# A change to a kernel

A Trainium2 kernel in Tile for eight cores. Each change is traced through the code before it is run; then its result is given, and at the end why.

## The inputs

From the reference program:

~~~python
kernel_name = 'mk_vit_tower_d1_tok_img768_r4_baa32f'
~~~

The reference program's inputs, by name, type and shape, before any split over the cores:

~~~text
x: bfloat16 [128, 3, 64, 64]
L0_tok_W: bfloat16 [192, 768]
L0_tok_b: bfloat16 [192]
L0_attn_W_attn: bfloat16 [192, 576]
L0_attn_b_attn: bfloat16 [576]
L0_attn_W_proj: bfloat16 [192, 192]
L0_attn_b_proj: bfloat16 [192]
L0_ffn_norm_scale: bfloat16 [192]
L0_ffn_gate_w: bfloat16 [16, 192]
L0_ffn_gate_b: bfloat16 [16]
L0_ffn_mlp1_w: bfloat16 [16, 768, 192]
L0_ffn_mlp1_b: bfloat16 [16, 768]
L0_ffn_mlp2_w: bfloat16 [16, 192, 384]
L0_ffn_mlp2_b: bfloat16 [16, 192]
~~~

## The kernel

This version passes the check below.

~~~python
import math
from contextlib import ExitStack
import numpy as np
import ml_dtypes
from concourse import mybir
from concourse.masks import make_identity
ACT = mybir.ActivationFunctionType
ALU = mybir.AluOpType
F32 = mybir.dt.float32
BF = mybir.dt.bfloat16
AX = mybir.AxisListType
NH, HD, T, C, E = 12, 16, 16, 192, 16
EPS = 1e-5
ALPHA = 1.702
SHIFT = 0.25
SILU_SET = "silu_and_others"
GLU_CAP = ALPHA * 7.0 / (1.0 + math.exp(-ALPHA * 7.0))
PR1 = 15.0
PRE1 = 1.55
POST0 = 1.0
EMB1 = 0.5
READY1 = 0.0
def input_shard_spec():
    ranks = ("core_a", "core_b", "hbm")
    return {
        "x": (ranks, None, None, None),
        "L0_ffn_mlp1_w": (ranks, None, None),
        "L0_ffn_mlp1_b": (ranks, None),
        "L0_ffn_mlp2_w": (ranks, None, None),
    }
def _bf16_constants():
    parts = {}
    sel = np.zeros((128, 128), np.float32)
    for p in range(128):
        sel[p, (p // 16) * 16:(p // 16) * 16 + 16] = 1.0
    parts["bd"] = sel
    qm = np.zeros((128, 96), np.float32)
    for p in range(96):
        qm[p, (p // 16) * 16:(p // 16) * 16 + 16] = 1.0
    parts["qm"] = qm
    cl = np.zeros((128, 96), np.float32)
    cr = np.zeros((128, 16), np.float32)
    for j in range(16):
        cl[j, j::16] = 1.0
        cr[j, j + 1:] = -1e30
    parts["cl"] = cl
    parts["cr"] = cr
    inv = 1.0 / 10000.0 ** (np.arange(0, HD, 2, dtype=np.float32) / HD)
    fr = np.arange(T, dtype=np.float32)[:, None] * inv[None, :]
    sin = np.repeat(np.sin(fr), 2, axis=-1)
    sin[:, 0::2] *= -1.0
    st = np.zeros((128, 2, 16), np.float32)
    for p in range(96):
        st[p, 0] = sin[:, p % 16] * 0.25
        st[p, 1] = sin[:, p % 16]
    parts["sin"] = st.reshape(128, 32)
    offs, cols, o = {}, [], 0
    for k, v in parts.items():
        offs[k] = (o, o + v.shape[1])
        o += v.shape[1]
        cols.append(v)
    cos = _cos_table().view(np.uint16)
    offs["cos"] = (o, o + cos.shape[1])
    return offs, np.concatenate([np.concatenate(cols, axis=1).astype(ml_dtypes.bfloat16).view(np.uint16), cos], axis=1)
def _cos_table():
    inv = 1.0 / 10000.0 ** (np.arange(0, HD, 2, dtype=np.float32) / HD)
    fr = np.arange(T, dtype=np.float32)[:, None] * inv[None, :]
    cos = np.repeat(np.cos(fr), 2, axis=-1)
    ct = np.zeros((128, 2, 16), np.float32)
    for p in range(96):
        ct[p, 0] = cos[:, p % 16] * 0.25
        ct[p, 1] = cos[:, p % 16]
    return ct.reshape(128, 32).astype(np.float32)
class Bank:
    def __init__(self, make, prev, cls=None):
        self.make, self.prev, self.ops, self.tile, self.cls, self.tag, self.left = make, prev, [], None, cls, None, 0
    def get(self):
        if self.tile is None:
            self.tile = self.make() if self.cls is None else self.make(self.tag)
        return self.tile
class Plan:
    LAT = 0.2
    def __init__(self):
        self.ops, self.last, self.wr, self.rd = [], {}, {}, {}
        self.xn, self.proj = [], []
        self.tags, self.limits, self.widen, self.dbanks = (), {}, None, {}
        self.fillers, self.warm, self.warm_at, self.cols = [], True, 5.0, {}
    def rot(self, tag, make):
        prev = self.last.get(tag)
        b = Bank(make, prev)
        self.last[tag] = b
        return b
    def dyn(self, cls, make):
        return Bank(make, None, cls)
    def op(self, eng, dur, fn, r=(), w=(), pr=0.0, ready=0.0, after=(), cols=None):
        i = len(self.ops)
        if cols is not None:
            self.cols[i] = cols
        deps = set(after)
        for k in r:
            deps.update(self.wr.get(k, ()))
            self.rd.setdefault(k, []).append(i)
        for k in w:
            deps.update(self.rd.get(k, ()))
            deps.update(self.wr.get(k, ()))
            self.wr.setdefault(k, []).append(i)
        for k in list(r) + list(w):
            b = k[0] if isinstance(k, tuple) else k
            if isinstance(b, Bank):
                if b.prev is not None:
                    deps.update(b.prev.ops)
                b.ops.append(i)
                if b.cls is not None and b not in self.dbanks.setdefault(i, []):
                    self.dbanks[i].append(b)
                    b.left += 1
        deps.discard(i)
        self.ops.append((eng, dur, fn, sorted(deps), pr, ready))
        return i
    def run(self):
        n = len(self.ops)
        users = [[] for _ in range(n)]
        left = [0] * n
        rt = [o[5] for o in self.ops]
        for i, o in enumerate(self.ops):
            left[i] = len(o[3])
            for d in o[3]:
                users[d].append(i)
        free, cand, order, fin, win = {}, {}, [], {}, []
        tag_free, held = {t: 0.0 for t in self.tags}, {}
        def begin(i):
            t = rt[i]
            for b in self.dbanks.get(i, ()):
                if b.tag is None:
                    if not tag_free or held.get(b.cls, 0) >= self.limits.get(b.cls, 99):
                        return 1e9
                    t = max(t, min(tag_free.values()))
            return t
        for i in range(n):
            if not left[i]:
                cand.setdefault(self.ops[i][0], []).append(i)
        for _ in range(n):
            best = None
            for e, lst in cand.items():
                if not lst:
                    continue
                f = free.get(e, 0.0)
                bt = {i: max(f, begin(i)) for i in lst}
                s0 = min(bt.values())
                if s0 > 1e8:
                    continue
                now = [i for i in lst if bt[i] <= s0 + 1e-9]
                c = min(now, key=lambda i: (self.ops[i][4], i))
                st = bt[c]
                for i in lst:
                    if self.ops[i][4] < self.ops[c][4] and bt[i] < st + 0.75 * self.ops[c][1]:
                        c, st = i, bt[i]
                if best is None or st < best[0]:
                    best = (st, e, c)
            assert best is not None, [(e, len(l)) for e, l in cand.items()]
            st, e, c = best
            cand[e].remove(c)
            for b in self.dbanks.get(c, ()):
                if b.tag is None:
                    b.tag = min(tag_free, key=tag_free.get)
                    del tag_free[b.tag]
                    held[b.cls] = held.get(b.cls, 0) + 1
            if c == self.widen:
                self.limits = {}
            dur = self.ops[c][1]
            if e == "PE":
                if self.warm and st > self.warm_at and self.ops[c][4] < 19:
                    dur *= 0.58
                f0 = free.get(e, 0.3)
                gap = st - f0
                per = 0.11 if st < self.warm_at else 0.066
                if self.ops[c][4] >= 19:
                    gap -= 0.22
                k = int((gap - 0.02) / per) if gap > 0.1 else 0
                win = [x for x in win if x[0] > st - 3.0]
                if sum(x[1] for x in win) + 128 * k < 3600 and st > 3.0:
                    k += 3
                for fn, first, last, lat in self.fillers:
                    if k and c != last and (0.0 if first is None else fin.get(first, 1e9)) + lat <= f0 + 1e-6 and last not in fin:
                        order.append((f0, (fn, k)))
                        win.append((st, 128 * k))
                        if f0 + k * per > st:
                            st = f0 + k * per
                        break
                win.append((st, self.cols.get(c, 300 * dur)))
            end = st + dur
            for b in self.dbanks.get(c, ()):
                b.left -= 1
                if not b.left:
                    tag_free[b.tag] = max([end] + [fin[i] for i in b.ops if i in fin]) + self.LAT
                    held[b.cls] -= 1
            fin[c] = end
            free[e] = end
            order.append((st, c))
            for u in users[c]:
                same = self.ops[u][0] == e
                lat = (0.13 if e == "DVE" else 0.06 if e == "ACT" else 0.0) if same else self.LAT
                rt[u] = max(rt[u], end + lat)
                left[u] -= 1
                if not left[u]:
                    cand.setdefault(self.ops[u][0], []).append(u)
        for _, c in order:
            if isinstance(c, tuple):
                c[0](c[1])
            else:
                self.ops[c][2]()
def kernel(tc, ins, outs):
    nc = tc.nc
    out = outs[0]
    offs, cb = _bf16_constants()
    cb_d = nc.inline_tensor(cb, name="cb")
    ET = mybir.EngineType
    with (
        tc.sbuf_pool(name="const", bufs=1) as cp,
        tc.sbuf_pool(name="act", bufs=1) as ap,
        tc.sbuf_pool(name="moe", bufs=1) as mp,
        tc.psum_pool(name="ps", bufs=1) as pp,
        ExitStack() as stack,
    ):
        W1 = cp.tile([128, 3, 8, 2, 384], BF, name="W1")
        W2 = cp.tile([128, 2, 8, 576], BF, name="W2")
        og = [cp.tile([64, 8, 384], BF, name=f"og{u}") for u in range(2)]
        stack.enter_context(tc.manual_schedule(engines={ET.PE, ET.Activation, ET.DVE, ET.Pool, ET.SP}))
        cc = stack.enter_context(tc.collective(
            replica_groups=[list(range(8))], shared_outs=[W1[:, :, :, j, :] for j in range(2)] + [W2[:], og[0][:], og[1][:]], sems=6))
        P = Plan()
        V, A_, G, T_ = nc.vector, nc.scalar, nc.gpsimd, nc.tensor
        def bank(tag, shape, dt=F32):
            if tag.startswith("acc"):
                return P.rot(tag, lambda: pp.tile(shape, dt, name="ps_" + tag, tag=tag))
            return P.dyn(tag, lambda t: pp.tile(shape, dt, name="ps_" + t, tag=t))
        def ring(nm, n, bufs, shape, dt=BF):
            tag = f"{nm}{n % bufs}"
            return P.rot(tag, lambda: mp.tile(shape, dt, name=tag, tag=tag))
        act = lambda n: 0.055 + n / 1200
        dvp = lambda n: 0.065 + n / 960
        dv2 = lambda n: 0.07 + n / 1920
        dv4 = lambda n: 0.065 + n / 3840
        pool2 = lambda n: 0.05 + n / 460
        x_sb = [cp.tile([96, 2, 512], BF, name=f"x_sb{u}") for u in range(2)]
        cbt = cp.tile([128, cb.shape[1]], mybir.dt.uint16, name="cbt")
        wk = cp.tile([96, 2, 768], BF, name="wk")
        ident = cp.tile([128, 128], BF, name="ident")
        tokb = cp.tile([1, 192], BF, name="tokb")
        w1n = cp.tile([128, 2, 6, 192], BF, name="w1n")
        w2n = cp.tile([96, 2, 2, 384], BF, name="w2n")
        wat = cp.tile([97, 2, 576], BF, name="wat")
        wpr = cp.tile([97, 2, 192], BF, name="wpr")
        gwn = cp.tile([16, 192], BF, name="gwn")
        nsr = cp.tile([1, 192], BF, name="nsr")
        gT = cp.tile([128, 3, 16], BF, name="gT")
        gs = cp.tile([128, 3, 16], F32, name="gs")
        gbr = cp.tile([128, 16], BF, name="gbr")
        b1n = cp.tile([128, 2, 6], BF, name="b1n")
        b4 = cp.tile([128, 2, 6], BF, name="b4")
        lb = cp.tile([128, 128], BF, name="lb")
        msh = cp.tile([128, 128], BF, name="msh")
        inv = cp.tile([128, 384], BF, name="inv")
        sel = cp.tile([128, 128], BF, name="sel")
        b4x = [cp.tile([128, 6, 64], BF, name=f"b4x{j}") for j in range(2)]
        vB = [cp.tile([128, 384], F32, name=f"vB{j}") for j in range(2)]
        b2 = cp.tile([128, 192], BF, name="b2")
        ones = cp.tile([128, 128], BF, name="ones")
        eps1 = cp.tile([128, 1], F32, name="eps1")
        eps2 = cp.tile([128, 1], F32, name="eps2")
        nhalf = cp.tile([128, 1], F32, name="nhalf")
        xnT = [cp.tile([97, 2, 128], BF, name=f"xnT{u}") for u in range(2)]
        yT = [cp.tile([97, 2, 128], BF, name=f"yT{u}") for u in range(2)]
        tT = [cp.tile([128, 3, 128], BF, name=f"tT{u}") for u in range(2)]
        vaug = [cp.tile([128, NH, 17], BF, name=f"vaug{u}") for u in range(2)]
        pat = [cp.tile([128, 6, 128], BF, name=f"pat{u}") for u in range(2)]
        xr = [cp.tile([96, 2, 4, 128], BF, name=f"xr{u}") for u in range(2)]
        wkT = cp.tile([128, 6, 192], BF, name="wkT")
        wrot = cp.tile([97, 2, 384], BF, name="wrot")
        nsc = cp.tile([128, 3], F32, name="nsc")
        m1 = cp.tile([128, 2, 3, 384], BF, name="m1")
        m2 = cp.tile([128, 2, 576], BF, name="m2")
        K = {k: cbt[:, a:b].bitcast(F32 if k == "cos" else BF) for k, (a, b) in offs.items()}
        cosT = K["cos"].rearrange("p (a t) -> p a t", a=2)
        sinT = K["sin"].rearrange("p (a t) -> p a t", a=2)
        rows = (96, 97)
        order = [2 * r + j for j in range(2) for r in range(8)]
        row = lambda name: ins[name][:].rearrange("(a c) -> a c", a=1)
        sp, aq, gq = nc.sync, nc.scalar, nc.gpsimd
        def load(key, eng, dst, src_, ready):
            P.op({id(sp): "SP", id(aq): "ACT", id(gq): "POOL"}[id(eng)], 0.01, lambda: eng.dma_start(out=dst, in_=src_), w=[key + "@"], pr=-5)
            P.op("X" + key, 0.0, lambda: None, r=[key + "@"], w=[key], ready=ready)
        for t_, k_ in ((gbr, "gTb"), (b2, "b2")):
            P.op("DVE", 0.07, lambda t_=t_: V.memset(t_[:], 0.0), w=[k_ + "@"], pr=-10)
        xs = ins["x"][:, :, :, :].rearrange("(u k b) c h w -> u k (b c h w)", u=2, k=2)
        load("x0", sp, x_sb[0][:], xs[0].rearrange("k (q f) -> q k f", f=512), 2.5)
        load("wk", aq, wk[:], ins["L0_tok_W"][:, :].rearrange("(k p) f -> p k f", p=96), 3.4)
        load("tokb", sp, tokb[:], row("L0_tok_b"), 3.6)
        load("x1", sp, x_sb[1][:], xs[1].rearrange("k (q f) -> q k f", f=512), 4.0)
        load("w1n0", aq, w1n[:, 0], ins["L0_ffn_mlp1_w"][0].rearrange("(p t) h -> p t h", p=128), 4.9)
        load("b1n", sp, b1n[:], ins["L0_ffn_mlp1_b"][:, :].rearrange("j (p t) -> p j t", p=128), 6.0)
        load("wat", sp, wat[0:96], ins["L0_attn_W_attn"][:, :].rearrange("(k p) f -> p k f", p=96), 5.7)
        load("wab", sp, wat[96:97, 1, :], row("L0_attn_b_attn"), 5.8)
        load("w2n", sp, w2n[:], ins["L0_ffn_mlp2_w"][:, :, :].rearrange("j (k p) i -> p j k i", p=96), 6.7)
        load("cbt", sp, cbt[:], cb_d[:, :], 7.2)
        load("gwn", gq, gwn[:], ins["L0_ffn_gate_w"][:, :], 7.5)
        load("nsr", gq, nsr[:], row("L0_ffn_norm_scale"), 7.5)
        load("w1n1", sp, w1n[:, 1], ins["L0_ffn_mlp1_w"][1].rearrange("(p t) h -> p t h", p=128), 8.0)
        load("wpr", sp, wpr[0:96], ins["L0_attn_W_proj"][:, :].rearrange("(k p) f -> p k f", p=96), 10.2)
        load("wpb", sp, wpr[96:97, 1, :], row("L0_attn_b_proj"), 10.5)
        load("gTb", sp, gbr[0:1, :], row("L0_ffn_gate_b"), 11.0)
        load("b2", sp, b2[0:16, :], ins["L0_ffn_mlp2_b"][:, :], 11.5)
        P.op("ACT", 1.3, lambda: nc.scalar.preload_act_table_set("natural_log_exp_and_others"), pr=-4)
        P.op("POOL", 1.0, lambda: make_identity(nc, ident[:]), w=["ident"], pr=-6)
        P.op("DVE", 0.07, lambda: V.memset(ones[:], 1.0), w=["ones"], pr=-5)
        P.op("DVE", 0.07, lambda: V.memset(eps1[:], EPS), w=["eps1"], pr=-5)
        P.op("DVE", 0.07, lambda: V.memset(eps2[:], EPS * EPS), w=["eps2"], pr=-5)
        P.op("DVE", 0.07, lambda: V.memset(nhalf[:], -0.5), w=["nhalf"], pr=-5)
        P.op("POOL", 0.1, lambda: G.memset(lb[:], 0.0), w=["lb"], pr=-5)
        for g in range(2):
            P.op("POOL", 0.1, lambda g=g: G.memset(lb[64 * g:64 * g + 64, 64 * g:64 * g + 64], -1.0), w=["lb"], pr=-5)
        P.op("POOL", 0.1, lambda: G.memset(msh[:], -SHIFT), w=["msh"], pr=-5)
        P.op("POOL", 0.3, lambda: G.memset(inv[:], 1.0 / SHIFT), w=["inv"], pr=-5)
        P.op("POOL", 0.1, lambda: G.memset(sel[:], 0.0), w=["sel"], pr=-5)
        P.op("POOL", 0.1, lambda: G.memset(sel[0:1, 64:128], 1.0), w=["sel"], pr=-5)
        for u in range(2):
            for lst, nm in ((xnT, "xnT"), (yT, "yT")):
                P.op("DVE", 0.27, lambda t_=lst[u]: V.memset(t_[96:97, :, :], 1.0), w=[f"{nm}o{u}"], pr=-4 + u)
            P.op("POOL", 0.06, lambda u=u: G.memset(vaug[u][:, :, 16:17], 1.0), w=[f"vo{u}"], pr=-5)
        wv = wk[:].rearrange("p k (s f c) -> p k s f c", s=2, c=3)
        zz = cp.tile([128, 128], BF, name="zz")
        P.op("DVE", 0.07, lambda: V.memset(zz[:], 0.0), w=["zz"], pr=-9)
        def filler(tag):
            spare = bank(tag, [128, 128])
            def fill(k):
                for _ in range(k):
                    T_.matmul(spare.get()[:], zz[:], zz[:], start=True, stop=True)
            return fill
        def side_filler(u):
            def fill(k):
                for _ in range(k):
                    T_.matmul(h[u].get()[:, 256:384], zz[:], zz[:], start=False, stop=False, skip_group_check=True)
            return fill
        fill3, fill4 = side_filler(0), side_filler(1)
        fill1 = filler("acc1")
        h = [bank(f"acc{u}", [128, 512]) for u in range(2)]
        def tok_weights(c, pr):
            ps = bank("p", [128, 2, 192], BF)
            def tr():
                for s in range(2):
                    for k in range(2):
                        T_.transpose(ps.get()[:, s, k * 96:(k + 1) * 96], wv[:, k, s, :, c], ident[0:96, 0:96])
            P.op("PE", 0.32, tr, r=["wk", "ident"], w=[ps], pr=pr)
            e, f, d = ("DVE", V.tensor_copy, dvp(384)) if c == 1 else ("ACT", A_.copy, act(384))
            P.op(e, d, lambda: f(out=wkT[:, 2 * c:2 * c + 2, :], in_=ps.get()[:]), r=[ps], w=["wkT"] if False else [("wkT", c)], pr=pr)
        def embed(u, pr):
            xv = x_sb[u][:].rearrange("p k (r w q) -> p k w r q", r=8, w=4, q=16)
            for k in range(2):
                ps = bank("p", [128, 4, 96], BF)
                e, f, d = ("DVE", V, 0.2)
                P.op(e, d, lambda k=k, f=f: f.tensor_copy(out=xr[u][:, k].rearrange("p w (r q) -> p w r q", q=16), in_=xv[:, k]), r=[f"x{u}"], w=[f"xr{u}{k}"], pr=pr, ready=READY1 * u)
                def tr(k=k, ps=ps):
                    for w in range(4):
                        T_.transpose(ps.get()[:, w, :], xr[u][:, k, w, :], ident[0:96, 0:96])
                P.op("PE", 0.32, tr, r=[f"xr{u}{k}", "ident"], w=[ps], pr=pr - 0.1)
                dv = pat[u][:].rearrange("p (c s) (k b h w) -> p c s k b h w", s=2, k=2, b=4, h=4)
                e, f, d = (("ACT", A_.copy, act(128)), ("DVE", V.tensor_copy, dvp(128)))[k if u == 0 else 0]
                for c in range(3):
                    P.op(e, d, lambda k=k, c=c, f=f, ps=ps: f(out=dv[:, c, :, k], in_=ps.get()[:].rearrange("p w (b c h s) -> p c s b h w", b=4, c=3, h=4)[:, c]),
                         r=[ps], w=[f"pat{u}{2 * c}", f"pat{u}{2 * c + 1}"] if False else [f"pat{u}{c}{k}"], pr=pr)
            for ch in range(6):
                if ch == 0 and u == 1:
                    P.fillers.append((fill1, None, len(P.ops), 0.0))
                P.op("PE", 0.16, lambda ch=ch: T_.matmul(h[u].get()[:, 0:192], pat[u][:, ch, :], wkT[:, ch, :], start=(ch == 0), stop=False),
                     r=[f"pat{u}{ch // 2}0", f"pat{u}{ch // 2}1", ("wkT", ch // 2)], w=[h[u]], pr=pr)
            P.op("PE", 0.16, lambda: T_.matmul(h[u].get()[:, 0:192], ones[0:1, :], tokb[:], start=False, stop=True), r=["ones", "tokb"], w=[h[u]], pr=pr)
        def rotated(pr):
            rv = wrot[:].rearrange("p k (i g) -> p k i g", g=2)
            av = wat[:, :, 0:384].rearrange("p k (i g) -> p k i g", g=2)
            for g in range(2):
                P.op("POOL", 0.52, lambda g=g: G.tensor_copy(rv[0:96, :, :, g], av[0:96, :, :, 1 - g]), r=["wat"], w=["wrot"], pr=pr)
                P.op("POOL", 0.31, lambda g=g: G.tensor_copy(rv[96:97, 1, :, g], av[96:97, 1, :, 1 - g]), r=["wab"], w=["wrot"], pr=pr)
        def norm_scale_column(pr):
            ps2 = bank("p", [128, 3])
            def mm():
                for k in range(3):
                    for lo in (0, 64):
                        T_.matmul(ps2.get()[lo:lo + 64, k:k + 1], nsr[:, k:192:3], ones[0:1, 0:1], start=True, stop=True)
            P.op("PE", 0.3, mm, r=["nsr", "ones"], w=[ps2], pr=pr)
            P.op("DVE", 0.07, lambda: V.tensor_copy(nsc[:], ps2.get()[:]), r=[ps2], w=["nsc"], pr=pr)
            P.op("DVE", 0.07, lambda: V.tensor_scalar(b4[:], b1n[:], 1.0 / SHIFT, None, op0=ALU.mult), r=["b1n"], w=["b4"], pr=pr)
        def small_prep(pr):
            ps = bank("p", [128, 3, 16], BF)
            def tr():
                for k in range(3):
                    for lo in (0, 64):
                        T_.transpose(ps.get()[lo:lo + 64, k, :], gwn[:, k:192:3], ident[0:16, 0:16])
            P.op("PE", 0.3, tr, r=["gwn", "ident"], w=[ps], pr=pr)
            P.op("DVE", 0.12, lambda: V.tensor_tensor(gs[:], ps.get()[:], nsc[:].unsqueeze(2).broadcast_to([128, 3, 16]), op=ALU.mult), r=[ps, "nsc"], w=["gs"], pr=pr)
            P.op("POOL", 0.15, lambda: G.tensor_copy(gT[:], gs[:]), r=["gs"], w=["gT0"], pr=pr)
            P.op("POOL", 0.15, lambda: G.tensor_tensor(gT[64:128], gs[64:128], gT[64:128], op=ALU.subtract), r=["gs", "gT0"], w=["gT"], pr=pr)
        incs = {}
        def weight_pieces2(j, pr):
            ps2 = bank("w", [128, 3, 192], BF)
            def tr2():
                for a in range(3):
                    for k in range(2):
                        T_.transpose(ps2.get()[:, a, k * 96:(k + 1) * 96], w2n[:, j, k, a:384:3], ident[0:96, 0:96])
            P.op("PE", 0.48, tr2, r=["w2n", "ident"], w=[ps2], pr=pr, cols=432)
            P.op("ACT", act(576), lambda: A_.copy(out=m2[:, j], in_=ps2.get()[:].rearrange("p a c -> p (a c)")), r=[ps2], w=[f"m2{3 * j}", f"m2{3 * j + 1}", f"m2{3 * j + 2}"], pr=pr)
        def weight_pieces(j, pr):
            for k in range(3):
                ps = bank("w", [128, 3, 128], BF)
                def tr(k=k, ps=ps):
                    for a in range(3):
                        T_.transpose(ps.get()[:, a, :], w1n[:, j, 2 * a:2 * a + 2, :].rearrange("p t c -> p (t c)")[:, k:384:3], ident[:])
                P.op("PE", 0.33, tr, r=[f"w1n{j}", "ident"], w=[ps], pr=pr, cols=384)
                P.op("ACT", act(384) + 0.1, lambda k=k, ps=ps: A_.activation(m1[:, j, k, :], ps.get()[:].rearrange("p a h -> p (a h)"), ACT.Identity, scale=nsc[:, k:k + 1]), r=[ps, "nsc"], w=[f"ms{j}{k}"], pr=pr)
            vp = bank("w", [128, 3, 128])
            for k in range(3):
                P.op("PE", 0.3, lambda k=k: T_.matmul(vp.get()[:], lb[:], m1[:, j, k, :], start=(k == 0), stop=False, skip_group_check=True),
                     r=[f"ms{j}{i_}" for i_ in range(3)] + ["lb"], w=[vp], pr=pr, cols=384)
            P.op("POOL", 0.9, lambda: G.tensor_copy(b4x[j][:], b4[:, j, :].unsqueeze(2).broadcast_to([128, 6, 64])), r=["b4"], w=[f"b4x{j}"], pr=pr - 1.4)
            def bmm():
                for a in range(3):
                    T_.matmul(vp.get()[:, a, :], b4x[j][:, 2 * a:2 * a + 2, :].rearrange("p g c -> p (g c)"), ident[:], start=False, stop=False, skip_group_check=True)
                T_.matmul(vp.get()[:], sel[:], inv[:], start=False, stop=True, skip_group_check=True)
            P.op("PE", 0.65, bmm, r=[f"b4x{j}", "ident", "sel", "inv"], w=[vp], pr=pr, cols=768)
            P.op("ACT", act(384), lambda: A_.activation(vB[j][:], vp.get()[:].rearrange("p a h -> p (a h)"), ACT.Copy, scale=1.0 / 192), r=[vp], w=[f"vB{j}"], pr=pr)
            for k in range(3):
                e, d, f = ("POOL", 0.88, G)
                P.op(e, d, lambda k=k, f=f: f.tensor_tensor(m1[:, j, k, :], m1[:, j, k, :], vB[j][:], op=ALU.add), r=[f"ms{j}{i_}" for i_ in range(3)] + [f"vB{j}"], w=[f"m1{3 * j + k}", f"ms{j}{k}"], pr=0.95 if e == "DVE" else pr)
        def send_weights(j):
            w1s = ([f"m1{3 * j + a}" for a in range(3)], 6.6, 2 * j,
                   lambda: cc.remote_dma_broadcast_einops(W1[:, :, :, j, :], m1[:, j], remote_sem=cc.sems[2 * j], repeat="R p k f -> S p k R f"))
            w2s = ([f"m2{3 * j}"], 3.3, 2 * j + 1,
                   lambda: cc.remote_dma_broadcast_einops(W2[:, j], m2[:, j], remote_sem=cc.sems[2 * j + 1], repeat="R p f -> S p R f"))
            for keys, t_net, s_, fn in ((w2s, w1s) if j == 0 else (w1s, w2s)):
                def send(s_=s_, fn=fn):
                    incs[s_] = fn()
                P.op("POOL", 0.2, send, r=keys, w=["order", ("sent", s_)], pr=-1)
                P.op("NET", t_net, lambda: None, r=[("sent", s_)], w=[("net", s_)])
                P.op(f"NETL{s_}", 0.5, lambda: None, r=[("net", s_)], w=[("W", s_)])
        def wait_all():
            for j in range(2):
                cc.wait_inc(cc.sems[2 * j], incs[2 * j], acquire=[W1[:, :, :, j, :]])
                cc.wait_inc(cc.sems[2 * j + 1], incs[2 * j + 1], acquire=[W2[:, j]])
        def layer_stats(nm, u, pr):
            st = ap.tile([128, 6], F32, name=f"st{nm}{u}")
            mv = ap.tile([128, 2], F32, name=f"mv{nm}{u}")
            P.op("DVE", 0.265, lambda: V.bn_stats(st[:], h[u].get()[:, 0:192]), r=[h[u]], w=[f"st{nm}{u}"], pr=pr)
            P.op("DVE", 0.075, lambda: V.bn_aggr(mv[:], st[:]), r=[f"st{nm}{u}"], w=[f"mv{nm}{u}"], pr=pr)
            return mv, f"mv{nm}{u}"
        def apply_act(o, ok, u, mv, r, rk, nm, pr, i_=None):
            nb = ap.tile([128, 1], F32, name=f"nb{nm}{u}")
            P.op("DVE", 0.07, lambda: V.scalar_tensor_tensor(nb[:], mv[:, 0:1], -1.0, r[:], op0=ALU.mult, op1=ALU.mult), r=[rk], w=[f"nb{nm}{u}"], pr=pr)
            P.op("ACT", 0.4, lambda: A_.activation(o[:], h[u].get()[:, 0:192], ACT.Identity, scale=r[:], bias=nb[:]), r=[h[u], f"nb{nm}{u}"], w=[ok], pr=pr)
        def rsq(mv, mvk, scale, eps, nm, u, pr):
            r = ap.tile([128, 1], F32, name=f"r{nm}{u}")
            lv = ap.tile([128, 1], F32, name=f"lv{nm}{u}")
            if nm != "a":
                P.op("DVE", 0.1, lambda: V.tensor_scalar(lv[:], mv[:, 1:2], scale, eps[:], op0=ALU.mult, op1=ALU.add), r=[mvk], w=[f"lv{nm}{u}"], pr=pr)
                P.op("POOL", 0.5, lambda: G.tensor_tensor(r[:], lv[:], nhalf[:], op=ALU.pow), r=[f"lv{nm}{u}", "nhalf"], w=[f"r{nm}{u}"], pr=pr)
            else:
                P.op("ACT", 0.19, lambda: A_.activation(lv[:], mv[:, 1:2], ACT.Ln, scale=scale, bias=eps[:]), r=[mvk, "eps1", "eps2"], w=[f"lv{nm}{u}"], pr=pr)
                P.op("ACT", 0.1, lambda: A_.activation(r[:], lv[:], ACT.Exp, scale=-0.5), r=[f"lv{nm}{u}"], w=[f"r{nm}{u}"], pr=pr)
            return r, f"r{nm}{u}"
        xn2s, bcs, cts = [None, None], [None, None], [None, None]
        def bcast(u, n_, tag, pr):
            bc = bank(tag, [128, 4, 128])
            def bmm():
                for q in range(4):
                    e = order[4 * n_ + q]
                    T_.matmul(bc.get()[:, q, :], ident[:, e:e + 1].broadcast_to([128, 128]), cts[u][:], start=True, stop=True)
            P.op("PE", 0.3, bmm, r=[f"ct{u}"], w=[bc], pr=pr, cols=64)
            if u == 1 and n_ % 2:
                P.op("DVE", dvp(512), lambda: V.tensor_scalar(bcs[u][:, 4 * n_:4 * n_ + 4, :], bc.get()[:], 1.0 / ALPHA, None, op0=ALU.mult), r=[bc], w=[f"bc{u}{n_}"], pr=pr)
            else:
                P.op("ACT", act(512), lambda: A_.activation(bcs[u][:, 4 * n_:4 * n_ + 4, :], bc.get()[:], ACT.Copy, scale=1.0 / ALPHA), r=[bc], w=[f"bc{u}{n_}"], pr=pr)
        def exp_tanh(d, o, shape, nm, rk, wk_, pr, dur):
            th, dn = (ap.tile(shape, F32, name=f"{n_}{nm}") for n_ in ("th", "dn"))
            P.op("ACT", dur, lambda: A_.activation(th[:], d, ACT.Tanh, scale=0.5), r=[rk, "silutab"], w=["th" + nm], pr=pr)
            P.op("DVE", dur, lambda: V.tensor_scalar(dn[:], th[:], -1.0, 1.0, op0=ALU.mult, op1=ALU.add), r=["th" + nm], w=["dn" + nm], pr=pr)
            P.op("DVE", dur, lambda: V.reciprocal(dn[:], dn[:]), r=["dn" + nm], w=["dr" + nm], pr=pr)
            P.op("DVE", dur, lambda: V.scalar_tensor_tensor(o, th[:], 1.0, dn[:], op0=ALU.add, op1=ALU.mult), r=["dr" + nm, "th" + nm], w=[wk_], pr=pr)
        def phase_a(u, pr, pr2=None):
            pe = 1.0 if u == 0 else 0.8
            mv, (rstd, rk) = ln1s[u]
            xn = ap.tile([128, 192], BF, name=f"xn{u}")
            if u == 0:
                P.op("DVE", 0.385, lambda: V.tensor_scalar(xn[:], h[u].get()[:, 0:192], mv[:, 0:1], rstd[:], op0=ALU.subtract, op1=ALU.mult), r=[h[u], rk], w=[f"xn{u}"], pr=pr)
            else:
                apply_act(xn, f"xn{u}", u, mv, rstd, rk, "a", pr)
            P.xn.append(len(P.ops) - 1)
            ps = bank("p", [96, 2, 128], BF)
            def tr(ps=ps):
                for k in range(2):
                    T_.transpose(ps.get()[:, k, :], xn[:, k * 96:(k + 1) * 96], ident[:])
            P.op("PE", 0.22, tr, r=[f"xn{u}"], w=[ps], pr=pr)
            if u == 0:
                P.op("DVE", 0.33, lambda ps=ps: V.tensor_copy(xnT[u][0:96], ps.get()[:]), r=[ps], w=[f"xnT{u}"], pr=pr)
            else:
                P.op("ACT", act(256), lambda ps=ps: A_.copy(out=xnT[u][0:96], in_=ps.get()[:]), r=[ps], w=[f"xnT{u}"], pr=pr)
            X = xnT[u]
            pq = []
            for g in range(2):
                p_ = bank("p", [96, 2, 2, 128])
                for i_, wsrc, wkk in ((0, wrot, "wrot"), (1, wat, "wat")):
                    def mm(g=g, p_=p_, i_=i_, wsrc=wsrc):
                        for a in range(2):
                            o = a * 192 + g * 96
                            for k in range(2):
                                n = rows[k]
                                T_.matmul(p_.get()[:, i_, a, :], wsrc[0:n, k, o:o + 96], X[0:n, k, :], start=(k == 0), stop=(k == 1))
                    P.op("PE", 0.43 * pe, mm, r=[f"xnT{u}", f"xnTo{u}", wkk, "wab"], w=[p_], pr=pr, cols=389)
                pq.append(p_)
            vp = bank("p", [128, 192])
            def mv_():
                for k in range(2):
                    n = rows[k]
                    T_.matmul(vp.get()[:], X[0:n, k, :], wat[0:n, k, 384:576], start=(k == 0), stop=(k == 1))
            P.op("PE", 0.32 * pe, mv_, r=[f"xnT{u}", f"xnTo{u}", "wat", "wab"], w=[vp], pr=pr + 0.3, cols=290)
            t4 = lambda t_: t_.rearrange("p a (b t) -> p a b t", t=16)
            tab = lambda t_: t_[0:96].unsqueeze(2).broadcast_to([96, 2, 8, 16])
            qcs, scs = [], []
            for g in range(2):
                rb = ap.tile([96, 2, 128], BF, name=f"rb{u}{g}")
                qc = ap.tile([96, 2, 128], BF, name=f"qc{u}{g}")
                qx = ap.tile([96, 8, 6, 16], BF, name=f"qx{u}{g}")
                P.op("DVE", dvp(256), lambda g=g, rb=rb: V.tensor_tensor(t4(rb[:]), t4(pq[g].get()[:, 0]), tab(sinT), op=ALU.mult), r=[pq[g], "cbt"], w=[f"rc{u}{g}"], pr=pr)
                P.op("DVE", dvp(256), lambda g=g, qc=qc: V.tensor_tensor(t4(qc[:]), t4(pq[g].get()[:, 1]), tab(cosT), op=ALU.mult), r=[pq[g], "cbt"], w=[f"qc{u}{g}"], pr=pr)
                P.op("DVE", dv2(256), lambda rb=rb, qc=qc: V.tensor_tensor(qc[:], qc[:], rb[:], op=ALU.add), r=[f"rc{u}{g}", f"qc{u}{g}"], w=[f"qd{u}{g}"], pr=pr)
                P.op("DVE", dv2(768), lambda qc=qc, qx=qx: V.tensor_tensor(
                    qx[:],
                    qc[:, 0].rearrange("p (b t) -> p b t", t=16).unsqueeze(2).broadcast_to([96, 8, 6, 16]),
                    K["qm"][0:96].rearrange("p (h t) -> p h t", t=16).unsqueeze(1).broadcast_to([96, 8, 6, 16]),
                    op=ALU.mult), r=[f"qd{u}{g}", "cbt"], w=[f"qx{u}{g}"], pr=pr)
                sc = bank("p", [96, 8, 16])
                P.op("PE", 0.11, lambda sc=sc: T_.matmul(sc.get()[:], K["cl"], K["cr"].unsqueeze(1).broadcast_to([128, 8, 16]), start=True, stop=False, skip_group_check=True),
                     r=["cbt", f"qd{u}{g}"], w=[sc], pr=pr)
                def smm(sc=sc, qc=qc, qx=qx):
                    for b in range(8):
                        T_.matmul(sc.get()[:, b, :], qx[:, b].rearrange("p h t -> p (h t)"), qc[:, 1, b * 16:(b + 1) * 16],
                                  start=False, stop=(b == 7), skip_group_check=True)
                P.op("PE", 0.65 * pe, smm, r=[f"qx{u}{g}", f"qd{u}{g}"], w=[sc], pr=pr, cols=96)
                scs.append(sc)
            P.op("ACT", act(192), lambda: A_.copy(out=vaug[u][:, :, 0:16], in_=vp.get()[:].rearrange("p (h d) -> p h d", d=16)), r=[vp], w=[f"v{u}"], pr=pr + 0.4)
            pr2 = pr if pr2 is None else pr2
            yn = ap.tile([128, 12, 16], BF, name=f"yn{u}")
            pxs = []
            for g in range(2):
                sc = scs[g]
                mx = ap.tile([96, 8], F32, name=f"mx{u}{g}")
                sd = ap.tile([96, 8, 16], F32, name=f"sd{u}{g}")
                pr_ = ap.tile([96, 128], BF, name=f"pr{u}{g}")
                pTs = ap.tile([128, 96], BF, name=f"pTs{u}{g}")
                px = ap.tile([128, 6, 8, 16], BF, name=f"px{u}{g}")
                P.op("DVE", 0.2, lambda sc=sc, mx=mx: V.tensor_reduce(mx[:], sc.get()[:], axis=AX.X, op=ALU.max), r=[sc], w=[f"mx{u}{g}"], pr=pr)
                P.op("DVE", 0.2, lambda sc=sc, mx=mx, sd=sd: V.tensor_tensor(sd[:], sc.get()[:], mx[:].unsqueeze(2).broadcast_to([96, 8, 16]), op=ALU.subtract), r=[sc, f"mx{u}{g}"], w=[f"sd{u}{g}"], pr=pr)
                sf = sd[:].rearrange("p a b -> p (a b)")
                P.op("ACT", 0.2, lambda sf=sf, pr_=pr_: A_.activation(pr_[:], sf, ACT.Exp), r=[f"sd{u}{g}"], w=[f"pr{u}{g}", "expdone"], pr=pr)
                pT = bank("p", [128, 96], BF)
                P.op("PE", 0.11, lambda pT=pT, pr_=pr_: T_.transpose(pT.get()[:], pr_[:], ident[0:96, 0:96]), r=[f"pr{u}{g}"], w=[pT], pr=pr2)
                P.op("ACT", 0.14, lambda pT=pT, pTs=pTs: A_.copy(out=pTs[:], in_=pT.get()[:]), r=[pT], w=[f"pTs{u}{g}"], pr=pr2)
                P.op("DVE", dv2(768), lambda px=px, pTs=pTs: V.tensor_tensor(
                    px[:],
                    pTs[:].rearrange("p (h t) -> p h t", t=16).unsqueeze(2).broadcast_to([128, 6, 8, 16]),
                    K["bd"].rearrange("p (b t) -> p b t", t=16).unsqueeze(1).broadcast_to([128, 6, 8, 16]),
                    op=ALU.mult), r=[f"pTs{u}{g}", "cbt"], w=[f"px{u}{g}"], pr=pr2)
                pxs.append(px)
            yield
            for g in range(2):
                y = bank("p", [128, 6, 17])
                def av(y=y, g=g):
                    for hh in range(6):
                        T_.matmul(y.get()[:, hh, :], pxs[g][:, hh].rearrange("p b t -> p (b t)"), vaug[u][:, 6 * g + hh, :], start=True, stop=True)
                P.op("PE", 0.18, av, r=[f"px{u}{g}", f"v{u}", f"vo{u}"], w=[y], pr=pr2)
                rs = ap.tile([128, 6, 1], F32, name=f"rs{u}{g}")
                P.op("DVE", 0.1, lambda y=y, rs=rs: V.reciprocal(rs[:], y.get()[:, :, 16:17]), r=[y], w=[f"rs{u}{g}"], pr=pr2)
                P.op("DVE", 0.17, lambda y=y, rs=rs, g=g: V.tensor_tensor(yn[:, 6 * g:6 * g + 6], y.get()[:, :, 0:16], rs[:].broadcast_to([128, 6, 16]), op=ALU.mult), r=[y, f"rs{u}{g}"], w=[f"yn{u}{g}"], pr=pr2)
                ps = bank("p", [96, 128], BF)
                P.op("PE", 0.11, lambda ps=ps, g=g: T_.transpose(ps.get()[:], yn[:].rearrange("p h d -> p (h d)")[:, g * 96:(g + 1) * 96], ident[:]), r=[f"yn{u}{g}"], w=[ps], pr=pr2)
                P.op("ACT", 0.16, lambda ps=ps, g=g: A_.copy(out=yT[u][0:96, g, :], in_=ps.get()[:]), r=[ps], w=[f"yT{u}{g}"], pr=pr2)
                P.proj.append(len(P.ops))
                P.op("PE", 0.16, lambda g=g: T_.matmul(h[u].get()[:, 0:192], yT[u][0:rows[g], g, :], wpr[0:rows[g], g, :], start=False, stop=(g == 1), skip_group_check=True),
                     r=[f"yT{u}{g}", f"yTo{u}", "wpr", "wpb"], w=[h[u]], pr=pr2)
                P.last_proj = len(P.ops) - 1
            mv2, mvk2 = layer_stats("b", u, pr2)
            fac, fk = rsq(mv2, mvk2, 1.0 + EPS, eps2, "b", u, pr2)
            tn = ap.tile([128, 192], BF, name=f"tn{u}")
            P.op("DVE", 0.385, lambda: V.tensor_scalar(tn[:], h[u].get()[:, 0:192], mv2[:, 0:1], fac[:], op0=ALU.subtract, op1=ALU.mult), r=[h[u], fk], w=[f"tn{u}"], pr=pr2)
            ps = bank("p", [128, 3, 128], BF)
            def tr2(ps=ps):
                for k in range(3):
                    for lo in (0, 64):
                        T_.transpose(ps.get()[lo:lo + 64, k, :], tn[:, k:192:3], ident[:])
            P.op("PE", 0.3, tr2, r=[f"tn{u}"], w=[ps], pr=pr2)
            P.op("ACT", act(384), lambda ps=ps: A_.activation(tT[u][:], ps.get()[:], ACT.Copy, bias=SHIFT), r=[ps], w=[f"tT{u}"], pr=pr2)
            pg = 16.0 if u == 0 else pr2
            gp = bank("p", [128, 16])
            def gmm():
                T_.matmul(gp.get()[:], ones[:], gbr[:], start=True, stop=False)
                for k in range(6):
                    T_.matmul(gp.get()[:], msh[:] if k < 3 else tT[u][:, k - 3, :], gT[:, k % 3, :], start=False, stop=(k == 5))
            P.op("PE", 0.25, gmm, r=[f"tT{u}", "gT", "gTb", "ones", "msh"], w=[gp], pr=pg)
            P.last_gate = len(P.ops) - 1
            mk = lambda nm, f, dt=F32: ap.tile([128, f], dt, name=f"{nm}{u}")
            m8, eg, em, es, er, cb_ = mk("m8", 8), mk("eg", 16), mk("em", 16), mk("es", 1), mk("er", 1), mk("comb", 16, BF)
            ct = ap.tile([128, 128], BF, name=f"combT{u}")
            P.op("POOL", 0.12, lambda: G.memset(ct[:], 0.0), w=[f"ct{u}"], pr=pr)
            P.op("DVE", 0.08, lambda: V.max(m8[:], gp.get()[:]), r=[gp], w=[f"m8{u}"], pr=pg)
            gd = mk("gd", 16)
            P.op("DVE", 0.12, lambda: V.tensor_scalar(gd[:], gp.get()[:], m8[:, 0:1], None, op0=ALU.subtract), r=[gp, f"m8{u}"], w=[f"gd{u}"], pr=pg)
            exp_tanh(gd[:], eg[:], [128, 16], f"g{u}", f"gd{u}", f"eg{u}", pg, 0.08)
            P.op("DVE", 0.15, lambda: V.scalar_tensor_tensor(em[:], gp.get()[:], m8[:, 3:4], eg[:], op0=ALU.is_ge, op1=ALU.mult, accum_out=es[:]), r=[gp, f"eg{u}", f"m8{u}"], w=[f"em{u}"], pr=pg)
            P.op("DVE", 0.075, lambda: V.reciprocal(er[:], es[:]), r=[f"em{u}"], w=[f"er{u}"], pr=pg)
            P.op("DVE", 0.14, lambda: V.tensor_scalar(cb_[:], em[:], er[:], None, op0=ALU.mult), r=[f"em{u}", f"er{u}"], w=[f"cb{u}"], pr=pg)
            ps3 = bank("p", [16, 128], BF)
            P.op("PE", 0.1, lambda: T_.transpose(ps3.get()[:], cb_[:], ident[:]), r=[f"cb{u}"], w=[ps3], pr=pg)
            P.op("DVE", 0.13, lambda: V.tensor_copy(ct[0:16, :], ps3.get()[:]), r=[ps3], w=[f"ct{u}"], pr=pg)
            bs = ap.tile([128, 16, 128], BF, name=f"bcs{u}")
            bcs[u] = bs
            cts[u] = ct
            for n_ in range(2 if u == 0 else 4):
                bcast(u, n_, "p", pg + 1)
            rstd2, rk2 = rsq(mv2, mvk2, 1.0, eps1, "c", u, pr2 + 23.0)
            x2 = ap.tile([128, 192], F32, name=f"xn2{u}")
            apply_act(x2, f"x2{u}", u, mv2, rstd2, rk2, "c", pr2 + 23.0)
            xn2s[u] = x2
            if u == 0:
                P.x2 = len(P.ops) - 1
            P.op("PE", 0.1, lambda: T_.matmul(h[u].get()[:, 0:192], ct[:], b2[:], start=False, stop=False, skip_group_check=True), r=[f"ct{u}", "b2"], w=[h[u]], pr=pr2 + 0.6)
        GL, LN = {}, {}
        pri = lambda i: (20.0, 40.0)[i // 12] + 0.1 * (i % 12)
        def split(i):
            u, n_ = divmod(i, 12)
            pc, hf = divmod(n_, 2)
            j, a = divmod(pc, 3)
            return u, n_, j, a, hf
        def slot(s):
            parts, keys, w = [], ["waited"], []
            for g, t_, dct in ((0, s, GL), (1, s - 1, LN)):
                if not 0 <= t_ < 48:
                    continue
                i, hh = divmod(t_, 2)
                if hh == 0:
                    dct[i] = bank("m", [128, 4, 128])
                u, _, j, a, hf = split(i)
                parts.append((g, dct[i], u, j, a, hf, 2 * hh))
                keys += [("W", 2 * j), f"tT{u}"]
                w.append(dct[i])
            def mm():
                for q in range(2):
                    for k in range(3):
                        for g, b_, u, j, a, hf, q0 in parts:
                            lo, hi = 64 * g, 64 * g + 64
                            T_.matmul(b_.get()[:, q0 + q, :], W1[lo:hi, k, 4 * hf + q0 + q, j, 128 * a:128 * a + 128], tT[u][lo:hi, k, :],
                                      start=(k == 0), stop=(k == 2))
            return P.op("PE", 0.4, mm, r=keys, w=w, pr=pri(min(s, 47) // 2) + 0.05 * (s % 2), cols=768)
        def glu(i):
            u, n_, j, a, hf = split(i)
            s_, s2 = (ring(nm, i, 4, [128, 4, 128]) for nm in ("s", "s2"))
            P.op("ACT", act(512), lambda: A_.activation(s_.get()[:], GL[i].get()[:], ACT.Silu, scale=ALPHA), r=[GL[i], "silutab"], w=[s_], pr=pri(i))
            P.op("DVE", dv4(512), lambda: V.tensor_scalar(s2.get()[:], s_.get()[:], GLU_CAP, None, op0=ALU.min), r=[s_], w=[s2], pr=pri(i))
            return s2
        def lin(i, s2):
            u, n_, j, a, hf = split(i)
            pr = pri(i)
            l0, l_, l2, a_ = (ring(nm, i, 4, [128, 4, 128]) for nm in ("l0", "l", "l2", "a"))
            clip = lambda i_: V.tensor_scalar(l_.get()[:], i_.get()[:], -6.0, 8.0, op0=ALU.max, op1=ALU.min)
            if (i % 3 != 2 and i not in (1, 4, 7)) or i >= 22:
                P.op("ACT", act(512), lambda: A_.copy(out=l0.get()[:], in_=LN[i].get()[:]), r=[LN[i]], w=[l0], pr=pr)
                P.op("DVE", dv4(512), lambda: clip(l0), r=[l0], w=[l_], pr=pr)
            else:
                P.op("DVE", dvp(512), lambda: clip(LN[i]), r=[LN[i]], w=[l_], pr=pr)
            c0 = 8 * j + 4 * hf
            mul = lambda eng: lambda: eng.tensor_tensor(l2.get()[:], l_.get()[:], bcs[u][:, c0:c0 + 4, :], op=ALU.mult)
            if i % 6 == 3 or i >= 22:
                P.op("DVE", dv2(512), mul(V), r=[l_, f"bc{u}{2 * j + hf}"], w=[l2], pr=pr)
            else:
                P.op("POOL", 1.16, mul(G), r=[l_, f"bc{u}{2 * j + hf}"], w=[l2], pr=pr)
            P.op("DVE", dv2(512), lambda: V.tensor_tensor(a_.get()[:], s2.get()[:], l2.get()[:], op=ALU.mult), r=[s2, l2], w=[a_], pr=pr)
            full = i >= 22
            def mm2():
                for q in range(4):
                    rhs = W2[:, j, 4 * hf + q, 192 * a:192 * a + 192]
                    if full:
                        T_.matmul(h[u].get()[:, 0:192], a_.get()[:, q, :], rhs, start=False, stop=(q == 3 and i == 23), skip_group_check=True)
                    else:
                        T_.matmul(h[u].get()[:, 0:192], a_.get()[0:64, q, :], rhs[0:64], start=False, stop=False, skip_group_check=True)
                        T_.matmul(h[1 - u].get()[:, 192:384], a_.get()[64:128, q, :], rhs[64:128], start=False, stop=False, skip_group_check=True)
            P.op("PE", 0.4, mm2, r=[a_, ("W", 2 * j + 1), "waited"], w=[h[u]] + ([] if full else [("hB", u)]), pr=pr, cols=768)
        def finish(u, pr):
            xb = ap.tile([128, 192], F32, name=f"xb{u}")
            P.op("DVE", 0.27, lambda: V.tensor_tensor(xb[:], h[1 - u].get()[:, 192:384], xn2s[u][:], op=ALU.add), r=[("hB", u), f"x2{u}"], w=[f"xb{u}"], pr=pr)
            ob = ap.tile([128, 192], BF, name=f"ob{u}")
            P.op("DVE", 0.27, lambda: V.tensor_tensor(ob[:], h[u].get()[:, 0:192], xb[:], op=ALU.add), r=[h[u], f"xb{u}"], w=[f"ob{u}"], pr=pr)
            def send():
                ogv = og[u][:].rearrange("q r (w f) -> q r w f", w=2)
                inc = cc.remote_dma_broadcast_einops(ogv, ob[:], remote_sem=cc.sems[4 + u], repeat="R (q w) f -> S q R w f", sizes={"w": 2})
                cc.wait_inc(cc.sems[4 + u], inc, acquire=[og[u][:]])
                nc.sync.dma_start(
                    out=out[:, :, :].rearrange("(r u b) (n w) c -> u (b n) r (w c)", r=8, u=2, w=2)[u],
                    in_=og[u][:],
                )
            P.op("POOL", 0.2, send, r=[f"ob{u}"], w=["order"], pr=pr)
        def moe():
            pend = {}
            for s in range(49):
                if s == 3:
                    P.fillers.append((fill3, x2_0, len(P.ops), 0.2))
                slot(s)
                if s % 2 == 1:
                    pend[s // 2] = glu(s // 2)
                elif s:
                    i = s // 2 - 1
                    lin(i, pend.pop(i))
                    if i in (3, 4):
                        bcast(0, i - 1, "m", pri(i))
                    if i in (11, 23):
                        finish(i // 12, pri(i) - 10)
        for c in range(3):
            tok_weights(c, 0.0)
        embed(0, 0.0)
        embed(1, EMB1)
        rotated(0.1)
        norm_scale_column(0.2)
        weight_pieces2(0, 0.9)
        weight_pieces(0, 1.5)
        send_weights(0)
        weight_pieces(1, 1.6)
        weight_pieces2(1, 5.5)
        send_weights(1)
        small_prep(9.0)
        ln1s = []
        for u, pr in ((0, 1.0), (1, 1.05)):
            mv_, mvk_ = layer_stats("a", u, pr)
            ln1s.append((mv_, rsq(mv_, mvk_, 1.0, eps1, "a", u, pr)))
        halves = [phase_a(0, 1.0, POST0), phase_a(1, PRE1, PR1)]
        for p_ in halves:
            next(p_)
        P.op("ACT", 1.3, lambda: nc.scalar.preload_act_table_set(SILU_SET), r=["expdone", "ra0", "ra1"], w=["silutab"], pr=1.2)
        list(halves[0])
        after0 = P.last_proj
        x2_0 = P.x2
        P.fillers.append((fill3, P.xn[0], after0, 0.2))
        P.op("POOL", 0.01, wait_all, r=["order"], w=["waited"], pr=10)
        list(halves[1])
        P.fillers.append((fill4, P.xn[1], P.proj[2], 0.2))
        P.tags, P.limits, P.widen = ("A0", "B0", "T0", "A1", "B1", "T1"), {"w": 2, "m": 3}, P.last_gate
        moe()
        P.run()
~~~

## The check

Each version is built for the chip and then run in the instruction-level simulator with its race detector on. The run must end, and the outputs must be finite and agree with the reference within bounds. A version can fail by a data race, a semaphore race, a deadlock, NaN or inf, wrong values, a read of memory that it has not written, or a refusal by the build. The simulator fills memory that was never written with NaN and refuses most reads of bytes that still belong to an earlier tile. Tile gives a tile its slot at its first write; tiles of one tag take their slots in the order in which the code first writes them, while other ready work may be reordered; a deadlock over slots is found when the kernel is built.

## Change 1, to the kernel above

~~~diff
--- before.py
+++ after.py
@@ -674,7 +674,7 @@
                 P.op("DVE", dvp(512), lambda: clip(LN[i]), r=[LN[i]], w=[l_], pr=pr)
             c0 = 8 * j + 4 * hf
             mul = lambda eng: lambda: eng.tensor_tensor(l2.get()[:], l_.get()[:], bcs[u][:, c0:c0 + 4, :], op=ALU.mult)
-            if i % 6 == 3 or i >= 22:
+            if (i % 6 == 3 and i < 22) or i == 23:
                 P.op("DVE", dv2(512), mul(V), r=[l_, f"bc{u}{2 * j + hf}"], w=[l2], pr=pr)
             else:
                 P.op("POOL", 1.16, mul(G), r=[l_, f"bc{u}{2 * j + hf}"], w=[l2], pr=pr)
@@ -691,7 +691,7 @@
             P.op("PE", 0.4, mm2, r=[a_, ("W", 2 * j + 1), "waited"], w=[h[u]] + ([] if full else [("hB", u)]), pr=pr, cols=768)
         def finish(u, pr):
             xb = ap.tile([128, 192], F32, name=f"xb{u}")
-            P.op("DVE", 0.27, lambda: V.tensor_tensor(xb[:], h[1 - u].get()[:, 192:384], xn2s[u][:], op=ALU.add), r=[("hB", u), f"x2{u}"], w=[f"xb{u}"], pr=pr)
+            P.op("DVE", 0.27, lambda: V.tensor_tensor(xb[:], h[1 - u].get()[:, 192:384], xn2s[u][:], op=ALU.add), r=[("hB", u), f"x2{u}"], w=[f"xb{u}"], pr=pr + 60)
             ob = ap.tile([128, 192], BF, name=f"ob{u}")
             P.op("DVE", 0.27, lambda: V.tensor_tensor(ob[:], h[u].get()[:, 0:192], xb[:], op=ALU.add), r=[h[u], f"xb{u}"], w=[f"ob{u}"], pr=pr)
             def send():
~~~

### Trace

1. Hunk one alters the engine choice for `mul` in `lin(i, s2)`: the test `i % 6 == 3 or i >= 22` becomes `(i % 6 == 3 and i < 22) or i == 23`. It touches the ring tiles `l_`, `l2` (four slots each), and `bcs[u]`. Hunk two alters the priority of the `xb` op in `finish` from `pr` to `pr + 60`. It touches `h[1 - u]` columns 192:384, `xn2s[u]` and `xb{u}`.

2. Which trips change engine in hunk one? For i = 3, 9, 15, 21 both tests hold, so DVE stays. For i = 22 the old test gave DVE and the new one falls to `P.op("POOL", 1.16, mul(G), ...)`. For i = 23 DVE stays. For i = 0 or 12 Pool stays. Exactly one multiply moves, that of i = 22.

3. Is the Pool operand set legal at i = 22? `l2`, `l_` come from `mp.tile`, in SBUF, and `bcs[1]` from `ap.tile`, in SBUF. The Trainium skill (PSUM) says GpSimd cannot touch PSUM; none of the three is there. Other trips, such as i = 20, issue the same instruction form with the same shapes [128, 4, 128] in BF. Here split(22) gives u=1, n_=10, pc=5, hf=0, j=1, a=2, so c0 = 8 and the slice 8:12 lies inside 16.

4. Who writes the bytes before that read? `l_` is written by `clip(l0)` on DVE, since i >= 22 takes the ACT copy branch; the op lists `r=[l_, "bc12"]`. Key `bc{u}{2*j+hf}` is `bc12`, written by `bcast(1, 2, ...)`, present because `range(2 if u == 0 else 4)` covers 0..3. The Plan orders issue, and Tile derives the semaphores from the accesses. `manual_schedule` fixes order on the engines; the context states "Tile removes all sync correctness burden", and Pool-after-DVE is a cross-engine dependence that the other Pool trips already carry. The reader, the `a_` multiply on DVE, waits on `l2` by the same tracking.

5. Can slot rotation be upset? `ring("l2", 22, 4)` gives tag `l22`, with the previous holder i = 18. In `op`, `deps.update(b.prev.ops)` places every use of i = 18's `l2` before i = 22's write, so first writes keep their order. No later trip uses `l22`, as i = 26 does not exist.

6. Could Pool's order stall? Pool's late list holds the multiplies, `finish` sends and `wait_all`. The send for u=0 includes `cc.wait_inc(cc.sems[4], ...)`, which sits in Pool's stream if that is where it is emitted. If Pool blocks there, the i = 22 multiply waits until all cores have sent `ob0`. Each core's `ob0` send precedes its own wait inside the same `send`, and `ob0` depends only on work of this core before it. Can `ob0` depend on the i = 22 multiply? That turns on hunk two.

7. Hunk two: `finish(0, pri(11) - 10)` gives pr = 21.1 - 10 = 11.1, so `xb0` gets 71.1; `finish(1, ...)` gives 31.1, so `xb1` gets 91.1. Larger numbers lose to smaller: `min(now, key=(pr, i))`. So `xb0` may be delayed on DVE behind trips 12 to 23, whose pr is 40 to 41.1. `ob0` follows `xb0` and the `send` follows `ob0`.

8. Does the delay form a cycle? The scheduler emits a topological order of `deps`: an op joins `cand` only when `left` is 0, so whatever the priorities, an order that `run` completes is a valid linear order. A cycle could come only from dependences unseen by Plan. `xb0` reads `h[1][:, 192:384]`; its key is `("hB", 0)`, not `h[1]`.

9. So the `key` must be tested: `k[0] if isinstance(k, tuple)` on `("hB", u)` is the string "hB", not a Bank, hence no bank dependence. What writes `h[1]` columns 192:384? `mm2` with u=0 only, i = 0..11, `h[1 - u]`; each lists `("hB", 0)`. For u=1 the writes go to `h[1][:, 0:192]` and `h[0][:, 192:384]`. `fill4` writes `h[1][:, 256:384]` with zeros, ending before `P.proj[2]`; it adds zero. Thus reading later yields the same values.

10. Does any start flag clear the bits in the meantime? After `embed`, every matmul on `h` has `start=False`. `fill1` uses tag acc1, before `h[1]` begins. The delayed read changes nothing there.

11. Same-bank reading against PE writing: `xb0` reads `h[1]`'s bank while trips 12 to 23 `mm2` write it. Tile serialises same-bank pairs of two engines, and the emission order settles which goes first. `ob0` reads `h[0]`, where u=1 trips also write columns 192:384; `r=[h[0]]` precedes no writer, and the values 0:192 are finished after i = 11.

12. Is `h[0][:,0:192]` still unaltered late? `fill3` writes 256:384 only and u=1 low halves go to `h[1]`. For i >= 22 full matmuls write `h[1][:, 0:192]` only. `xn2s[0]` is an `ap` tile under its own name, with no later writer. Late reads are sound.

13. Does the order across cores matter? All cores run one program, so both sends and waits match in order, even if u=1 went first; semaphores 4 and 5 differ.

14. The faults found are none. The riskiest new access is the late `xb0` read of `h[1]`'s bank among u=1 `mm2` writes, closed by `("hB", u)` and Tile's bank serialisation. The forecast is a pass with later output for half 0.

Verdict before the run: it passes the check (chance of passing: 91 in 100).

### Result

The version failed with a data race.

~~~text
concourse.bass_interp.WorkerRaceCondition: Worker process crashed during simulation: 1 (exit code 1), 2 (exit code 1), 3 (exit code 1), 4 (exit code 1), 5 (exit code 1), 7 (exit code 1), 8 (exit code 1)
Worker 1 raised bass_rust.PsumBankConflict: PSUM bank conflict (core 0): PE WRITE(ps_acc1_412) and the earlier PE WRITE(ps_acc1_412) both use PSUM bank 0, partitions 0-31, and nothing orders them: the earlier instruction is PE instruction #1720 and engine PE is only synchronized with PE instructions through #1638. PSUM collision: two Tensor Engine matmuls from different row tiles (stationary operands at SBUF partitions 64 and 0, tiling mode 64x128) write the same PSUM bank quadrant (partitions 0-127 and 0-127) without ordering. The PE array runs different row tiles of one tiling mode concurren [cut]
Prior Instruction I-1566 :  PE Matmult out=[dt.float32@ps_acc1_412_set+192:[[512, 128], [1, 192]]] in=[dt.bfloat16@W2_107_set+598848:[[9216, 64], [1, 192]], dt.bfloat16@a3_1540_set+33152:[[512, 64], [1, 128]]] start_tensor_calc=False stop_tensor_calc=False tile_size=(64, 128) tile_position=(64, 0) ldweights=False  layer=timed_kernel
Current Instruction I-1603 :  PE Matmult out=[dt.float32@ps_acc1_412_set:[[512, 128], [1, 192]]] in=[dt.bfloat16@W2_107_set:[[9216, 64], [1, 192]], dt.bfloat16@a0_1582_set:[[512, 64], [1, 128]]] start_tensor_calc=False stop_tensor_calc=False tile_size=(64, 128) tile_position=(0, 0) ldweights=False  layer=timed_kernel
Prior Instruction Traceback:
File "kernel.py", line 751, in kernel
P.run()
File "kernel.py", line 210, in run
self.ops[c][2]()
File "kernel.py", line 690, in mm2
T_.matmul(h[1 - u].get()[:, 192:384], a_.get()[64:128, q, :], rhs[64:128], start=False, stop=False, skip_group_check=True)
~~~

## Trying a fix

Worker 1 reports two PE writes of `ps_acc1_412`, which is `h[1]`. For prior I-1566, 598848 = 64·9216 + 4608 + 7·576 + 384: `j=1`, expert slot 7, `a=2`, rows 64:128, hence `mm2` of i = 11. Current I-1603 reads `W2` offset 0 and `a0`: i = 12, rows 0:64. The earlier is PE #1720; PE is synchronised through #1638. The row-tile sentence is cut. Formerly `xb0` read `h[1]` after i = 11 and before i = 12, so Tile's waits PE to DVE to PE ordered them; `ob0` did likewise for `h[0]`. Hunk two's `pr + 60` lets i = 12 be issued first. A repair must put both reads back between the halves. Scaling the 60 by `u` does that at the source; `xb1` has no later row-tile writes behind it.

~~~diff
--- before.py
+++ after.py
@@ -692,5 +692,5 @@
         def finish(u, pr):
             xb = ap.tile([128, 192], F32, name=f"xb{u}")
-            P.op("DVE", 0.27, lambda: V.tensor_tensor(xb[:], h[1 - u].get()[:, 192:384], xn2s[u][:], op=ALU.add), r=[("hB", u), f"x2{u}"], w=[f"xb{u}"], pr=pr + 60)
+            P.op("DVE", 0.27, lambda: V.tensor_tensor(xb[:], h[1 - u].get()[:, 192:384], xn2s[u][:], op=ALU.add), r=[("hB", u), f"x2{u}"], w=[f"xb{u}"], pr=pr + 60 * u)
             ob = ap.tile([128, 192], BF, name=f"ob{u}")
             P.op("DVE", 0.27, lambda: V.tensor_tensor(ob[:], h[u].get()[:, 0:192], xb[:], op=ALU.add), r=[h[u], f"xb{u}"], w=[f"ob{u}"], pr=pr)
~~~

With `xb0` again at 11.1, the plan makes the passing kernel's choices until trip 22, so both reads separate the row tiles. `xb1` stays at 91.1 and the i = 22 multiply stays on Pool. After i = 21 only full-height matmuls write `h[1]`, and none writes `h[0]`, so the late `xb1` read is safe. No tile or slot is added. The remaining risk is a tail fault from the new order of `xb1` and trips 22 and 23. Chance of passing: 93 in 100.

The patched version passed the check.

The patched version passed, so trips 11 and 12 no longer meet unordered in the simulator; it was not run on a chip. This cures the fault but gives up the delay of `xb0`. "A repair must put both reads back" is too strong: any wait that orders the halves on each bank, beyond PE queue order, would do. The `mm2` ops of trips 12 to 23 still have no Plan edge from `xb0` or `ob0`, so only the plan's priorities and estimated times keep those reads between the halves. Neither hunk was run alone.

## Why change 1 failed

The rule is in the failing run's message and in the Trainium skill's PSUM page: different row tiles may not write one bank at once. The page gives error 1004 from four fp32 columns per matmul up, and silently wrong sums at one or two; these matmuls are 192 columns wide, so a chip that ran the two together would be expected to end with 1004. Before the change the reads on DVE protected these lines, since Tile orders PE against another engine on one bank but adds nothing to queue order between two PE writes.

The trace in hindsight. Step 11 stopped short: "Tile serialises same-bank pairs of two engines, and the emission order settles which goes first." That is true of DVE against PE, but the step never asked about PE against PE. Step 9 had already listed both groups of writers to the bank of `h[1]`, but not their row slices, `a_.get()[64:128, q, :]` for u=0 and `a_.get()[0:64, q, :]` for u=1. Step 7 had found `xb0` moving behind trips 12 to 23, so what that read had ordered was the missing question. Plan gives no edge either: `mm2` lists `h[u]` and `("hB", u)`, never `h[1 - u]`. Step 14 was false in finding no fault and forecasting a pass: Tile does order the late read itself, but `("hB", u)` puts `xb0` after trips 0 to 11 and does not put it before trip 12.

Step 6 was loose too: `cc.wait_inc` only declares a coming count and holds no engine by default, so it could not stall the i = 22 multiply. Its claim that `ob0` depends only on work of this core was false: the `mm2` results that `ob0` reads need `W1` and `W2`, which the peers also push. The step left its question open and step 8 closed only the Plan part. Hunk one, the move to Pool, plays no part in the reported pair, and the patched version passed with it in place.

To carry over. When a change moves or removes another engine's access to a PSUM bank, check whether that access was the only thing ordering two groups of matmuls into the bank, and compare the tiling modes and the start partitions of their stationary slices: different row tiles of one tiling mode that write the same bank quadrant need more than PE queue order.
